# A change to a kernel

A Trainium2 kernel in raw Bass. Each change is traced through the code before it is run; then its result is given, and at the end why.

## The inputs

From the reference program:

~~~python
kernel_name = 'mk_conv_preact_d2_conv_nchw64_20f656'
~~~

The reference program's inputs, by name, type and shape:

~~~text
x: float32 [8, 64, 256, 256]
L0_conv_conv1_w: float32 [64, 64, 1, 1]
L0_conv_conv1_b: float32 [64]
L0_conv_dw1_w: float32 [64, 1, 1, 1]
L0_conv_dw1_b: float32 [64]
L0_conv_dw2_w: float32 [64, 1, 3, 3]
L0_conv_dw2_b: float32 [64]
L0_conv_dw3_w: float32 [64, 1, 5, 5]
L0_conv_dw3_b: float32 [64]
L0_conv_pw_w: float32 [64, 192, 1, 1]
L0_conv_pw_b: float32 [64]
L0_conv_ca_w1: float32 [8, 64, 1, 1]
L0_conv_ca_w2: float32 [64, 8, 1, 1]
L0_conv_sa_w: float32 [1, 2, 7, 7]
L0_conv_sa_b: float32 [1]
L0_conv_gn_g: float32 [64]
L0_conv_gn_b: float32 [64]
L1_conv_w_hidden: float32 [304, 64]
L1_conv_w_dw: float32 [304, 1, 3, 3]
L1_conv_w_proj: float32 [64, 228]
L1_conv_fft_param: float32 [76, 1, 1, 8, 5]
L1_conv_ln1_w: float32 [76]
L1_conv_ln1_b: float32 [76]
L1_conv_ln2_w: float32 [76]
L1_conv_ln2_b: float32 [76]
L1_conv_ln3_w: float32 [76]
L1_conv_ln3_b: float32 [76]
~~~

## The kernel

This version passes the check below. Parts that the changes do not touch are left out, as marked.

~~~python
import concourse.bass as bass
from concourse import mybir
from concourse.alu_op_type import AluOpType as ALU
from contextlib import ExitStack
F32 = mybir.dt.float32
ACT = mybir.ActivationFunctionType
AX = mybir.AxisListType
C, H, W = 64, 256, 256
# ... lines 9 to 14 stand in the diff
P = 8
NF = P * (P // 2 + 1)
NF2 = 2 * NF
BLK = 4
SBN = BLK * E
NSB = (H // P) * (W // (16 * BLK))
PROWS = H // P
SBROW = NSB // PROWS
LBODY = 8
# ... lines 24 to 28 left out
def build(nc, B, io, out):
    ctx = ExitStack()
    with ctx:
        def sb(name, shape):
            return ctx.enter_context(nc.sbuf_tensor(name, shape, F32))
        def sem(name):
            return ctx.enter_context(nc.semaphore(name))
# ... lines 36 to 49 stand in the diff
        avg2, avg8, avgq, swapq = (consts[:, 130 + 128 * k:258 + 128 * k] for k in range(4))
        ones_row = sb("ones_row", [1, 128])
        W1 = sb("W1", [128, 128])
        cols = sb("cols", [128, 64])
        b1 = cols[:, 0:1]
        cbias = cols[:, 1:2]
        gn_g, gn_b = cols[:, 2:3], cols[:, 3:4]
# ... lines 57 to 62 left out
        stats = sb("stats", [128, UNITS, 6])
# ... lines 64 to 68 left out
        WP = sb("WP", [128, 3, C])
        FR = sb("FR", [128, NF2])
        FI = sb("FI", [128, NF2])
        GR = sb("GR", [NF2, 128])
        GI = sb("GI", [NF2, 128])
        hring = work[:, 0:HR * 260].rearrange("p (r w) -> p r w", w=260)
        yring = work[:, 2080:2080 + 4 * 512].rearrange("p (k n) -> p k n", k=4)
# ... lines 76 to 89 stand in the diff
            a = arena[0:parts, used[0]:used[0] + n]
            used[0] += n
            return a
        xraw = carve(128, 2 * P * W).rearrange("p (a r w) -> p a r w", a=2, w=W)
        ynorm = carve(128, 2 * 2 * (W + 2) * P).rearrange("p (k a w r) -> p k a w r", k=2, a=2, r=P)
        stage = carve(128, P * W).rearrange("p (r w) -> p r w", w=W)
        ostage = (stage[0:64], stage[64:128])
        hdw = carve(128, 4 * BLK * E4).rearrange("p (k b n) -> p k b n", k=4, b=BLK)
# ... lines 98 to 111 left out
        cat = carve(128, 2 * BLK * E4).rearrange("p (k b n) -> p k b n", k=2, b=BLK)
# ... lines 113 to 119 left out
        dwc = carve(128, 35)
# ... lines 121 to 130 left out
        psum = ctx.enter_context(nc.psum_tensor("psum", [128, 8, 512], F32))
        def bank(k):
            return psum[:, k, :]
# ... lines 134 to 145 left out
        gn = sem("gn_small")
        gmm = sem("gn_matmul")
        gact = sem("gn_act")
# ... lines 149 to 155 stand in the diff
        zs_done = sem("z_plus_y")
        img_done = sem("h_image")
        red_done = sem("h_reduced")
        cp_done = sem("scaled_copy")
        tr_done = sem("transposed")
        map_done = sem("maps_done")
        sac_done = sem("sa_conv")
# ... lines 163 to 175 stand in the diff
        xp_done = sem("patch_rows_loaded")
        yp_done = sem("patch_rows_normalised")
        conv_done = sem("conv_done")
# ... lines 179 to 194 left out
        amp_done = sem("amplitudes")
# ... lines 196 to 204 left out
        vcp_done = sem("vv_in_cat")
        cat_done = sem("cat_done")
        proj_done = sem("proj_done")
# ... lines 208 to 211 left out
        def unit(t):
            return img[:, bass.ds(2 * t, 2), :]
        def pairs(a):
# ... lines 215 to 229 stand in the diff
        G_V, G_A, G_M = 26, 5, 10
        rows3 = (128, 128, E4 - 256)
        def tuse(m, s, k):
# ... lines 233 to 261 left out
        def _(sp):
            sp.wait_ge(memset_done, 1)
            for dst, src in loads:
                sp.dma_start(dst, src).then_inc(loaded, 16)
            sp.wait_ge(wp4_done, 1)
            for dst, src in packs:
                sp.dma_start(dst, src).then_inc(packed, 16)
            sp.wait_ge(setup_done, 1)
            sp.dma_start(band7d, band7_new.rearrange("p n u -> p (n u)")).then_inc(band_stored, 16)
            sp.wait_ge(band_stored, 16)
            sp.wait_ge(packed, 16 * len(packs))
            sp.sem_inc(image_done, 1)
            with sp.Fori(0, B) as b:
                sp.wait_ge(image_done, b + 1)
                xv = x_in[bass.ds(b, 1)].rearrange("o c (i q) w -> (o q) c i w", q=2)
                def load_x(i):
                    for k in range(4):
                        for q in range(2):
                            sp.dma_start(img[64 * q:64 * q + 64, bass.ds(i * 32 + 8 * k, 8), :],
                                         xv[q, :, bass.ds(i * 32 + 8 * k, 8), :]).then_inc(x_in_sems[k], 16)
                load_x(0)
                with sp.Fori(1, N_CHUNKS // 4) as i:
                    sp.wait_ge(stat_done, b * UNITS + i * 16)
                    load_x(i)
                sp.wait_ge(red_done, b * UNITS + UNITS)
                sp.dma_start(band7.rearrange("p n u -> p (n u)"), band7d).then_inc(band_loaded, 16)
                x1v = x1d[bass.ds(b, 1), :, 1:H + 1, :].rearrange("o c (i q) w -> (o q) c i w", q=2)
                def load_again(j, k):
                    for q in range(2):
# ... lines 291 to 314 stand in the diff
                sp.wait_ge(pad_stored, b * 32 + 32)
                sp.wait_ge(ln_ready, b + 1)
                sv = x1d[bass.ds(b, 1)].rearrange("o c r w -> (o c) r w")
                ov = out[bass.ds(b, 1)].rearrange("o c r w -> (o c) r w")
                def load_rows(j):
                    for half, a, dy in ((0, 0, 0), (1, 0, 1), (0, 1, 2), (1, 1, 2)):
                        sp.dma_start(xraw[64 * half:64 * half + 64, a],
                                     sv[:, bass.ds(j * 8 + dy, 8), :]).then_inc(xp_done, 16)
                def store_rows(j, k):
                    sp.wait_ge(res_done, b * NSB + j * SBROW + SBROW)
                    sp.dma_start(ov[:, bass.ds(j * 8, 8), :], ostage[k]).then_inc(st_sems[k], 16)
                def load_residual(j, k):
                    sp.dma_start(ostage[k], sv[:, bass.ds(j * 8 + 1, 8), :]).then_inc(os_sems[k], 16)
# ... lines 328 to 330 left out
                sp.wait_ge(yp_done, b * PROWS + 1)
                load_rows(1)
                with sp.Fori(1, PROWS // 2) as i:
                    for k in range(2):
                        sp.wait_ge(yp_done, b * PROWS + i * 2 + k)
                        load_rows(i * 2 + k)
                        store_rows(i * 2 + (k - 2), k)
                        sp.wait_ge(st_sems[k], b * 256 + i * 16)
# ... lines 339 to 345 left out
        def _(pe):
            mm = nc.tensor.matmul
            pe.wait_ge(loaded, 16 * len(loads))
            pe.wait_ge(memset_done, 2)
            for q in range(2):
                for j in range(3):
                    last = mm(psum[64 * q:64 * q + 64, 0, 0:1], pwT[0:64, j, :], dbc[0:64, j:j + 1],
# ... lines 353 to 360 left out
            with pe.Fori(0, B) as b:
                pe.wait_ge(image_done, b + 1)
                def stat(matrix, rhs, need):
                    pe.wait_ge(gn, b * G_V + need)
                    mm(psum[:, 7, 0:1], matrix, rhs, start=True, stop=True).then_inc(gmm, 1)
# ... lines 366 to 368 left out
                def convs(m, s, g):
                    if s < N0:
# ... lines 371 to 373 left out
                        mm(bank(s % 2), W1[:, :], yring[:, s % 4, :], start=True, stop=True).then_inc(c1_done, 1)
# ... lines 375 to 377 left out
                    pe.wait_ge(h_done, b * UNITS + (m if t < N0 - 1 else m - 1))
                    if t >= 2:
                        pe.wait_ge(z_done, b * UNITS + m - 3)
                    if t == N0 - 1:
# ... lines 382 to 389 stand in the diff
                        else:
# ... lines 391 to 398 stand in the diff
                pe.wait_ge(gn, b * G_V + 10)
                mm(psum[0:8, 7, 0:2], caw1[:, :], cols[:, 26:28], start=True, stop=True).then_inc(gmm, 1)
                pe.wait_ge(gact, b * G_A + 2)
                mm(psum[:, 7, 0:2], caw2[:, :], cols[0:8, 28:30], start=True, stop=True).then_inc(gmm, 1)
                def transposes(m, s, g):
                    pe.wait_ge(cp_done, b * UNITS + m + 1)
                    if s >= 2:
                        pe.wait_ge(map_done, b * UNITS + m - 1)
                    for r in range(2):
                        for hf in range(2):
                            last = mm(psum[:, 2 * (s % 2) + r, 130 * hf:130 * hf + 130],
                                      cring[:, s % 2, 256 * r + 128 * hf:256 * r + 128 * hf + 128],
                                      diag130, start=True, stop=True)
                    last.then_inc(tr_done, 1)
# ... lines 413 to 415 left out
                for ho in range(2):
                    hi = 1 - ho
                    p0, u0 = (96, 96) if hi == 1 else (0, 256)
                    for n in range(14):
                        a, dy = n // 7, n % 7
                        mm(psum[:, 4, 256 * ho:256 * ho + 256], band7[:, n, 128 - BAND_LO:256 - BAND_LO],
                           maps[:, a, ho, dy:dy + H], start=(n == 0), stop=(n == 13))
                    for n in range(14):
                        a, dy = n // 7, n % 7
                        last = mm(psum[p0:p0 + 32, 4, 256 * ho:256 * ho + 256],
                                  band7[:, n, u0 - BAND_LO:u0 + 32 - BAND_LO],
                                  maps[:, a, hi, dy:dy + H], start=False, stop=(n == 13), skip_group_check=True)
# ... lines 428 to 439 stand in the diff
                stat(avg8, mean_col, 12)
                stat(avg8, var_col, 15)
# ... lines 442 to 444 left out
                def idft(n, t):
                    pe.wait_ge(outs_done, b * NSB + n + 1)
                    for j in range(3):
# ... lines 448 to 451 left out
                        mm(o, GI[:, :], outs[:, 2 * j + 1, :], start=False, stop=True).then_inc(idft_done, 1)
                def conv(n, t, row):
                    k = (t // SBROW) % 2
                    if t % SBROW == 0:
                        pe.wait_ge(yp_done, b * PROWS + row + 1)
# ... lines 457 to 475 left out
                def transpose_cat(n, t, m, s):
# ... lines 477 to 481 left out
                    for k, rows in enumerate(rows3):
                        for q in range(BLK):
                            last = nc.tensor.transpose(psum[0:rows, 2 + k, 128 * q:128 * q + 128],
                                                       cat[:, t % 2, q, 128 * k:128 * k + rows], ident)
                        last.then_inc(dft_done, 1)
                def project(n, t, m, s):
                    pe.wait_ge(ft_done, b * USES + (use(m, s, 3) if s < NSB else tuse(m, s, 2)) + 1)
                    for k, rows in enumerate(rows3):
                        last = mm(psum[0:64, 2, :], WP[0:rows, k, :], catT[0:rows, k, :],
                                  start=(k == 0), stop=(k == 2))
                    last.then_inc(proj_done, 1)
# ... lines 493 to 505 left out
        def _(act):
            fn = nc.scalar.activation
            with act.Fori(0, B) as b:
                act.wait_ge(image_done, b + 1)
                def root(k, need):
                    act.wait_ge(gn, b * G_V + need)
                    fn(cols[:, 22:23], cols[:, 21:22], ACT.Sqrt).then_inc(gact, 1)
                root(1, 5)
                def silus(m, s, g):
                    if s < N0:
# ... lines 516 to 532 stand in the diff
                            put(far, 1, 2 * s - 1)
                        else:
                            fn(far[64:128, 0:1, 2:2 + W], c1[64:128, 1:2, :], ACT.Silu, bias=b1[64:128])
                        put(far, 0, 2 * s + 1).then_inc(h_done, 1)
                    if 3 <= s < N0 + 3:
                        t = s - 3
                        act.wait_ge(c5_done, b * UNITS + m - 2)
                        if t >= 2:
                            act.wait_ge(img_done, b * UNITS + m - 4)
                        fn(zring[:, t % 2, :], bank(2 + t % 2), ACT.Silu, bias=cbias).then_inc(z_done, 1)
                    if s >= 4:
                        act.wait_ge(zs_done, b * UNITS + m - 3)
                        fn(unit(m - 4), pairs(zring[:, (s - 4) % 2, :]), ACT.Silu).then_inc(img_done, 1)
                bodies(act, silus, N0, 4, BODY)
                act.wait_ge(gmm, b * G_M + 5)
                fn(cols[0:8, 28:30], psum[0:8, 7, 0:2], ACT.Relu).then_inc(gact, 1)
                act.wait_ge(gn, b * G_V + 11)
                ca = cols[:, 31:32]
# ... lines 551 to 560 stand in the diff
                act.wait_ge(sa_done, b + 1)
                def sa_rows(m, s, g):
                    if s >= 2:
                        act.wait_ge(sab_done, b * UNITS + m - 1)
                    fn(saring[:, s % 2],
                       bc(sa[:, :, bass.ds(m * 4, 4)], 64), ACT.Copy).then_inc(sar_done, 1)
                bodies(act, sa_rows, N0, 0, BODY)
# ... lines 568 to 576 stand in the diff
                act.wait_ge(ln_ready, b + 1)
                def evacuate(n, t, q):
                    act.wait_ge(conv_done, b * 4 * NSB + 4 * n + (q + 1))
                    if t >= 4 and q == 0:
                        act.wait_ge(vv_done, b * NSB + n - 3)
                        act.wait_ge(vcp_done, b * NSB + n - 3)
                    fn(hdw[:, t % 4, q, :], psum[:, q % 2, 0:E4], ACT.Copy).then_inc(hdw_done, 1)
                def layer1(m, s, g):
                    n, t, k = m - 1, s - 1, (s - 1) % 2
                    new, old = 0 <= t < NSB, 3 <= s < NSB + 3
                    rbase, lbase = b * 3 * NSB + 3 * n, b * 3 * NSB + 3 * m - 9
                    if new:
                        act.wait_ge(vpar_done, b * NSB + n + 1)
                        act.wait_ge(qk_done, b * NSB + n + 1)
                        if t >= 1:
                            act.wait_ge(n2_done, b * NSB + n)
# ... lines 593 to 598 stand in the diff
                            act.wait_ge(dev_done, lbase + (j + 1))
                            if s >= 4 and j == 0:
                                act.wait_ge(var_done, b * 2 * NSB + 2 * m - 7)
                            fn(devsq[:, j], dev[:, (s - 3) % 2, j], ACT.Square).then_inc(dsq_done, 1)
                    if s < NSB:
                        evacuate(m, s, 2)
                    if new:
                        act.wait_ge(guard_done, b * NSB + n + 1)
                        fn(mask[:, 0:6, :], gspec, ACT.Square)
# ... lines 608 to 618 stand in the diff
                            if s >= 5 and c == 0:
                                act.wait_ge(proj_done, b * NSB + m - 4)
                            fn(catT[0:rows, c, :], psum[0:rows, 2 + c, :], ACT.Copy).then_inc(ft_done, 1)
                    if s < NSB:
                        if s >= 2:
                            act.wait_ge(guard_done, b * NSB + m - 1)
                        for c in range(6):
                            act.wait_ge(dft_done, b * USES + use(m, s, c) + 1)
                            fn(spec[:, s % 2, (0, 1, 2, 3, 6, 7)[c], :], psum[0:NF2, 2 + c % 3, 0:SBN],
                               ACT.Copy).then_inc(ft_done, 1)
                    if new:
# ... lines 630 to 632 left out
                        fn(lnn[:, :, :], n2[:, :, :], ACT.Ln, scale=65536.0).then_inc(rs_act, 1)
                    if old:
# ... lines 635 to 637 left out
                        fn(lnst[:, 2, :], lnst[:, 1, :], ACT.Ln).then_inc(lr_act, 1)
                    if old:
                        act.wait_ge(lr_act, lbase + 1)
                        fn(lnst[:, 3, :], lnst[:, 2, :], ACT.Exp, scale=-0.5).then_inc(lr_act, 1)
                        act.wait_ge(lr_act, lbase + 2)
                        fn(lnst[:, 4, :], lnst[:, 3, :], ACT.Square).then_inc(lr_act, 1)
                    if new:
# ... lines 645 to 647 left out
                        fn(r0[:, :, :], lnn[:, :, :], ACT.Exp, scale=-0.5, bias=half_ln[0:NF2]).then_inc(rs_act, 1)
                        act.wait_ge(rs_act, rbase + 2)
                        fn(lnn[:, :, :], r0[:, :, :], ACT.Square).then_inc(rs_act, 1)
                bodies(act, layer1, NSB, 4, LBODY)
        @block.gpsimd
# ... lines 653 to 658 stand in the diff
                    if 3 <= s < NSB + 3:
                        pool.wait_ge(dsq_done, b * 3 * NSB + 3 * m - 6)
                        for j in range(3):
                            last = tt(dev[:, (s - 3) % 2, j], dev[:, (s - 3) % 2, j], hdw[:, (s - 3) % 4, :, 3 * E:E4], ALU.mult)
                        last.then_inc(vv_done, 1)
                    if 0 <= t < NSB:
# ... lines 665 to 669 left out
                        tt(prod[:, 3, :], gspec[:, 0, :], gspec[:, 3, :], ALU.mult).then_inc(sprod_done, 1)
# ... lines 671 to 674 left out
                        tt(cross[:, t % 2, 1, :], prod[:, 2, :], prod[:, 3, :], ALU.subtract).then_inc(cross_done, 1)
# ... lines 676 to 679 left out
                        tt(n2[:, :, :], sv[:, :, 0, :], sv[:, :, 1, :], ALU.add).then_inc(n2_done, 1)
# ... lines 681 to 695 left out
        def _(dve):
# ... lines 697 to 719 left out
            for tap in range(9):
                at = (tap // 3 + 1) * 5 + tap % 3 + 1
                v.scalar_tensor_tensor(dense5[:, at, :], pwT[:, 1, :], dwc[:, 1 + tap:2 + tap],
                                       dense5[:, at, :], ALU.mult, ALU.add)
            link(v.memset(padrow[:, :], 0.0))
            link(v.scalar_tensor_tensor(dense5[:, 12, :], pwT[:, 0, :], dwc[:, 0:1],
                                        dense5[:, 12, :], ALU.mult, ALU.add))
            for part, qi, e in ((0, 0, 0), (0, 1, 0), (1, 0, 1), (1, 1, -1)):
                for qo in range(2):
# ... lines 729 to 737 stand in the diff
                                                 saw[:, 7 * n + dx:7 * n + dx + 1], band7_new[:, n, :],
                                                 ALU.mult, ALU.add)
                link(ins)
            for dx in range(3):
                for q in range(2):
                    v.tensor_tensor(WA[64 * q:64 * q + 64, dx, :], whT[64 * q:64 * q + 64],
                                    wdb[64 * q:64 * q + 64, 3 * q + dx, :], ALU.mult)
# ... lines 745 to 757 left out
            with dve.Fori(0, B) as b:
                dve.wait_ge(image_done, b + 1)
                at = [0]
                def small(ins):
                    at[0] += 1
                    ins.then_inc(gn, 1)
                    dve.wait_ge(gn, b * G_V + at[0])
                def group_norm(st, mm0, acts):
                    v.memset(cols[:, 45:46], 0.0)
                    small(v.bn_aggr(cols[:, 16:18], st))
                    dve.wait_ge(gmm, b * G_M + mm0 + 1)
                    small(v.tensor_copy(cols[:, 18:19], psum[:, 7, 0:1]))
                    small(v.tensor_tensor(cols[:, 19:20], cols[:, 16:17], cols[:, 18:19], ALU.subtract))
                    small(v.scalar_tensor_tensor(cols[:, 20:21], cols[:, 19:20], cols[:, 19:20],
                                                 cols[:, 17:18], ALU.mult, ALU.add))
                    dve.wait_ge(gmm, b * G_M + mm0 + 2)
# ... lines 774 to 780 stand in the diff
                v.memset(far[0:64, 0, 2:2 + W], 0.0)
                with dve.Fori(0, N_CHUNKS // 4) as i:
                    for k in range(4):
                        dve.wait_ge(x_in_sems[k], b * 128 + i * 32 + 32)
                        for u in range(4):
                            t = i * 16 + (4 * k + u)
                            v.bn_stats(stats[:, bass.ds(t, 1), :],
                                       img[:, bass.ds(t * 2, 2), :]).then_inc(stat_done, 1)
                dve.wait_ge(stat_done, b * UNITS + UNITS)
                group_norm(stats[:, :, :], 0, 1)
                mean, rstd, ca = cols[:, 18:19], cols[:, 23:24], cols[:, 31:32]
                def mix(m, s, g):
                    if s < N0:
                        if s >= 4:
                            dve.wait_ge(c1_done, b * UNITS + m - 3)
                            dve.wait_ge(zs_done, b * UNITS + m - 3)
                        v.tensor_scalar(pairs(yring[:, s % 4, :]), unit(m), mean, rstd,
# ... lines 798 to 804 stand in the diff
                    if 2 <= s < N0 + 2:
                        t = s - 2
# ... lines 807 to 824 stand in the diff
                        v.tensor_reduce(sms[:, bass.ds(m - 5, 1)], unit(m - 5), AX.XY,
                                        ALU.add).then_inc(red_done, 1)
                bodies(dve, mix, N0, 5, BODY)
                dve.wait_ge(red_done, b * UNITS + UNITS)
                small(v.tensor_reduce(cols[:, 24:25], sms[:, :], AX.X, ALU.add))
                small(v.tensor_reduce(cols[:, 25:26], mxs[:, :], AX.X, ALU.max))
# ... lines 831 to 838 left out
                def reduce_maps(m, s, g):
                    dve.wait_ge(tr_done, b * UNITS + m + 1)
                    for r in range(2):
                        o = psum[:, 2 * (s % 2) + r, 0:260].rearrange("p (h n) -> p h n", h=2)
                        rows = bass.ds(m * 4 + (2 * r + 3), 2)
                        v.tensor_reduce(maps[:, 1, :, rows], o[:, :, 0:128].rearrange("p h (q c) -> p h q c", q=2),
                                        AX.X, ALU.max)
                        last = v.tensor_copy(maps[:, 0, :, rows], o[:, :, 128:130])
                    last.then_inc(map_done, 1)
# ... lines 848 to 874 stand in the diff
                for k in range(2):
                    v.memset(ynorm[:, k, 0, 0:1, :], 0.0)
                    v.memset(ynorm[:, k, 0, W + 1:W + 2, :], 0.0)
                    v.memset(ynorm[0:64, k, 1, 0:1, :], 0.0)
                    v.memset(ynorm[0:64, k, 1, W + 1:W + 2, :], 0.0)
                    last = v.memset(ynorm[64:128, k, 1, W:W + 2, :], 0.0)
                last.then_inc(ln_ready, 1)
                def guard(n, t):
                    k = t % 2
                    dve.wait_ge(abs_done, b * NSB + n + 1)
                    v.tensor_scalar(mask, mask, THR, BIG, ALU.is_ge, ALU.mult).then_inc(mask_done, 1)
# ... lines 886 to 893 left out
                    v.scalar_tensor_tensor(gv[:, k].rearrange(flat), mask[:, 6:8, :].rearrange(flat), THR,
                                           spec[:, k, 6:8, :].rearrange(flat), ALU.add, ALU.max).then_inc(guard_done, 1)
                def newton(n, t):
                    dve.wait_ge(rs_act, b * 3 * NSB + 3 * n + 3)
                    v.scalar_tensor_tensor(lnn[:, :, :], lnn[:, :, :], -0.5, n2[:, :, :],
                                           ALU.mult, ALU.mult).then_inc(rs_dve, 1)
                    dve.wait_ge(rs_dve, b * 2 * NSB + 2 * n + 1)
                    v.scalar_tensor_tensor(roots, lnn[:, :, :], 1.5, r0[:, :, :],
                                           ALU.add, ALU.mult).then_inc(rs_dve, 1)
# ... lines 903 to 908 stand in the diff
                    v.tensor_tensor(amps[:, 2, :], mags[:, 0, :], roots[:, 3, :], ALU.mult).then_inc(amp_done, 1)
                def spectra(n, t):
                    dve.wait_ge(amp_done, b * NSB + n + 1)
# ... lines 912 to 914 left out
                    for j, (amp, z) in enumerate(((1, cross[:, t % 2]), (2, gv[:, t % 2]), (0, cross[:, t % 2]))):
                        last = v.tensor_tensor(outs[:, 2 * j:2 * j + 2, :], z[:, 0:2, :],
                                               amps[:, amp, :].unsqueeze(1).to_broadcast([NF2, 2, SBN]), ALU.mult)
                    last.then_inc(outs_done, 1)
                def deviations(n, t):
                    if t >= 2:
                        dve.wait_ge(cat_done, b * NSB + n - 1)
                    for j in range(3):
                        dve.wait_ge(idft_done, b * 3 * NSB + 3 * n + (j + 1))
                        o = psum[:, 5 + j, 0:SBN].rearrange("p (b e) -> p b e", e=E)
                        v.tensor_reduce(lnst[:, 6, 4 * j:4 * j + 4], o, AX.X, ALU.add).then_inc(sum_done, 1)
                        dve.wait_ge(sum_done, b * 3 * NSB + 3 * n + (j + 1))
                        v.scalar_tensor_tensor(dev[:, t % 2, j], bc(lnst[:, 6, 4 * j:4 * j + 4], E), -1.0 / E, o,
                                               ALU.mult, ALU.add).then_inc(dev_done, 1)
                def variances(n, t):
                    dve.wait_ge(dsq_done, b * 3 * NSB + 3 * n + 3)
                    v.tensor_reduce(lnst[:, 0, :], devsq.rearrange("p j b e -> p (j b) e"), AX.X,
                                    ALU.add).then_inc(var_done, 1)
# ... lines 933 to 935 left out
                def normalised(n, t):
# ... lines 937 to 946 left out
                    for j in range(3):
                        last = v.tensor_tensor(cat[:, t % 2, :, E * j:E * j + E], dev[:, t % 2, j],
                                               bc(lnst[:, 7, 4 * j:4 * j + 4], E), ALU.mult)
                    last.then_inc(cat_done, 1)
                def residual1(n, t, loads_):
# ... lines 952 to 957 left out
                    v.tensor_tensor(o, o, psum[0:64, 2, :].rearrange("p (w r) -> p r w", r=P),
                                    ALU.add).then_inc(res_done, 1)
                def normalise_rows(row, k, part):
                    if part == 0:
                        dve.wait_ge(xp_done, b * 64 * PROWS + row * 64 + 64)
                        if not isinstance(row, int) or row >= 2:
                            dve.wait_ge(conv_done, b * 4 * NSB + row * 16 - 16)
# ... lines 965 to 969 left out
                def layer1(m, s, g):
# ... lines 971 to 973 left out
                    if s % SBROW >= 1 and s < NSB - SBROW:
                        row = m // SBROW if isinstance(m, int) else g * 2 + (s % LBODY) // SBROW
                        normalise_rows(row + 1, (s // SBROW + 1) % 2, s % SBROW - 1)
                    if s >= 5:
                        residual1(m - 5, s - 5, (m - 5) // 8 + 1 if isinstance(m, int) else g + (s % LBODY >= 5))
                    if 3 <= s < NSB + 3:
                        deviations(m - 3, s - 3)
                    if 4 <= s < NSB + 4:
# ... lines 982 to 991 stand in the diff
    import numpy as np
    f = np.float32
# ... lines 994 to 1019 left out
def kernel(**inputs):
# ... lines 1021 to 1026 left out
    laid = dict(
# ... lines 1028 to 1031 left out
        dwc=np.concatenate([g[L0 + f"dw{k}_w"].reshape(C, -1) for k in (1, 2, 3)], 1),
# ... lines 1033 to 1054 left out
~~~

## The check

Each version is built for the chip and then run in the instruction-level simulator with its race detector on. The run must end, and the outputs must be finite and agree with the reference within bounds. A version can fail by a data race, a semaphore race, a deadlock, NaN or inf, wrong values, a read of memory that it has not written, or a refusal by the build. The simulator fills memory that was never written with NaN and refuses most reads of bytes that still belong to an earlier tile. The race detector takes semaphore waits and drains, with what follows from them, as order. Queue order serves between TensorE's matmuls and transposes, except in the row-tile case below; on another engine it does not order a compute instruction's write after an earlier compute instruction's read, whatever the distance. It also counts as data races, when nothing orders them, two engines on one PSUM bank and 32-partition quadrant, reads included; two matmuls from different row tiles of one tiling mode into one bank and quadrant; and two Pool instructions in which different Q7 cores both read or both write the same 16 partitions, the cores being counted from each operand's start partition. A wait on an engine's compute instruction covers its earlier compute instructions. Most reads of SBUF or PSUM bytes last written under another tensor's name are refused, padding included.

## Change 1, to the kernel above

~~~diff
--- before.py
+++ after.py
@@ -9,6 +9,7 @@
 RP = H // 2
 UNITS = RP // 2
 BODY = 4
+TAPS = 9
 HR = 8
 E = 76
 E4 = 4 * E
@@ -36,14 +37,14 @@
         x_in = io["x"]
         band7d = nc.dram_tensor("band7_scratch", (128, 14 * BAND_N), F32).ap()
         x1d = nc.dram_tensor("x1_scratch", (B, C, H + 2, W), F32).ap()
-        WORK = 10800
+        WORK = 12612
         AREA = 46200
         arena = sb("arena", [128, AREA])
         img = arena[:, 0:RP * W].rearrange("p (r w) -> p r w", w=W)
         work = arena[:, RP * W:RP * W + WORK]
         K5 = sb("K5", [128, 2, 5, 128])
         PW5 = sb("PW5", [128, 128])
-        far_w = sb("far_w", [128, 5])
+        tap_w = sb("tap_w", [128, TAPS])
         consts = sb("consts", [128, 130 + 4 * 128])
         diag130 = consts[:, 0:130]
         ident = consts[:, 0:128]
@@ -76,14 +77,15 @@
         zring = work[:, 4128:4128 + 2 * 512].rearrange("p (k n) -> p k n", k=2)
         near = work[:, 5300:5300 + HR * 260].rearrange("p (r w) -> p r w", w=260)
         far = work[:, 7400:7400 + HR * 260].rearrange("p (r w) -> p r w", w=260)
-        fsum = work[:, 9500:9500 + 2 * 512].rearrange("p (k n) -> p k n", k=2)
+        swap = work[:, 10532:10532 + HR * 260].rearrange("p (r w) -> p r w", w=260)
+        tapsum = work[:, 9500:9500 + 2 * 512].rearrange("p (k n) -> p k n", k=2)
         cring = work[:, 0:2 * 512].rearrange("p (k n) -> p k n", k=2)
         saring = work[:, 2600:2600 + 2 * 512].rearrange("p (k h r c) -> p k h r c", k=2, h=2, r=4)
         band7 = work[:, 2600:2600 + 14 * BAND_N].rearrange("p (n u) -> p n u", n=14)
         maps = work[:, 1040:1040 + 4 * (H + 6)].rearrange("p (a h r) -> p a h r", a=2, h=2)
         sa = work[:, 2088:2088 + 2 * H].rearrange("p (h r) -> p h r", h=2)
-        xring = work[:, 0:2 * 2048].rearrange("p (k n) -> p k n", k=2)
-        gring = work[:, 4096:4096 + 2 * 512].rearrange("p (k n) -> p k n", k=2)
+        xring = work[:, 1600:1600 + 4 * 2048].rearrange("p (k n) -> p k n", k=4)
+        gring = work[:, 9792:9792 + 4 * 512].rearrange("p (k n) -> p k n", k=4)
         padrow = sb("padrow", [64, W])
         used = [0]
         def carve(parts, n):
@@ -149,7 +151,7 @@
         y_done = sem("y_done")
         c1_done = sem("conv1_done")
         h_done = sem("h_done")
-        far_done = sem("far_taps")
+        taps_done = sem("depthwise_taps")
         edge_done = sem("zeros_below")
         c5_done = sem("conv5_done")
         z_done = sem("z_done")
@@ -163,13 +165,14 @@
         sa_done = sem("sa_done")
         sar_done = sem("sa_rows")
         sab_done = sem("sa_broadcast")
-        out2_done = sem("sa_ca_h")
+        ca_done = sem("ca_h_odd")
+        out2_done = (sem("sa_ca_h_even"), sem("sa_ca_h_odd"))
         st2_done = sem("out_stats")
-        xr_sems = [sem(f"x_again{k}") for k in range(2)]
+        xr_sems = [sem(f"x_again{k}") for k in range(4)]
         gs_done = sem("gn_silu")
-        x1_done = sem("x1_done")
+        x1_done = (sem("x1_even"), sem("x1_odd"))
         st3_done = sem("x1_stats")
-        x1_stored = [sem(f"x1_stored{k}") for k in range(2)]
+        x1_stored = [sem(f"x1_stored{k}") for k in range(4)]
         pad_done = sem("pad_row")
         pad_stored = sem("pad_stored")
         ln_ready = sem("layer1_ready")
@@ -215,15 +218,16 @@
             return a.rearrange("p (r w) -> p r w", w=W)
         def bc(a, n):
             return a.unsqueeze(len(a.shape)).to_broadcast(list(a.shape) + [n])
-        def bodies(eng, step, n_steps, lag, size, last=0):
-            for m in range(PEEL):
+        def bodies(eng, step, n_steps, lag, size, last=0, peel=8):
+            for m in range(peel):
                 step(m, m, m // size)
-            with eng.Fori(PEEL // size, (n_steps - last) // size) as i:
+            with eng.Fori(peel // size, (n_steps - last) // size) as i:
                 for u in range(size):
-                    step(i * size + u, PEEL + u, i)
+                    step(i * size + u, peel + u, i)
             for m in range(n_steps - last, n_steps + lag):
                 step(m, m, m // size)
-        PEEL = 8
+        def pair_of(m, s, g, size):
+            return m // 2 if isinstance(m, int) else g * (size // 2) + s % size // 2
         N0 = UNITS
         N_CHUNKS = RP // 8
         USES = 9 * NSB
@@ -291,24 +295,29 @@
                         sp.dma_start(pairs(xring[64 * q:64 * q + 64, k, :]),
                                      xv[q, :, bass.ds(j * 8, 8), :]).then_inc(xr_sems[k], 16)
                 def store_x1(j, k):
-                    sp.wait_ge(x1_done, b * UNITS + j * 4 + 4)
+                    for par in range(2):
+                        sp.wait_ge(x1_done[par], b * (UNITS // 2) + j * 2 + 2)
                     for q in range(2):
                         sp.dma_start(x1v[q, :, bass.ds(j * 8, 8), :],
                                      pairs(xring[64 * q:64 * q + 64, k, :])).then_inc(x1_stored[k], 16)
-                sp.wait_ge(out2_done, b * UNITS + UNITS)
-                load_again(0, 0)
-                load_again(1, 1)
-                with sp.Fori(0, N_CHUNKS // 2 - 1) as i:
-                    for k in range(2):
-                        store_x1(i * 2 + k, k)
-                        sp.wait_ge(st3_done, b * UNITS + i * 8 + (4 * k + 4))
-                        sp.wait_ge(x1_stored[k], b * 256 + i * 32 + 32)
-                        load_again(i * 2 + (k + 2), k)
-                for k in range(2):
-                    store_x1(N_CHUNKS - 2 + k, k)
+                sp.wait_ge(sac_done, b + 1)
+                for j in range(3):
+                    load_again(j, j + 1)
+                for par in range(2):
+                    sp.wait_ge(out2_done[par], b * (UNITS // 2) + UNITS // 2)
+                load_again(3, 0)
+                with sp.Fori(0, N_CHUNKS // 4 - 1) as i:
+                    for j in range(4):
+                        k = (j + 1) % 4
+                        store_x1(i * 4 + j, k)
+                        sp.wait_ge(st3_done, b * UNITS + i * 16 + (4 * j + 4))
+                        sp.wait_ge(x1_stored[k], b * 128 + i * 32 + 32)
+                        load_again(i * 4 + (j + 4), k)
+                for j in range(4):
+                    store_x1(N_CHUNKS - 4 + j, (j + 1) % 4)
                 sp.wait_ge(pad_done, b + 1)
-                for k in range(2):
-                    sp.wait_ge(x1_stored[k], b * 256 + 256)
+                for k in range(4):
+                    sp.wait_ge(x1_stored[k], b * 128 + 128)
                 for r in (H + 1, 0):
                     sp.dma_start(x1d[bass.ds(b, 1), :, r:r + 1, :].rearrange("o c r w -> (o c) (r w)"),
                                  padrow[:, :]).then_inc(pad_stored, 16)
@@ -382,8 +391,8 @@
                         pe.wait_ge(edge_done, b + 1)
                     o = psum[:, 2 + t % 2, :]
                     at, above = (2 * t) % HR, (2 * t + 1) % HR
-                    for dx in range(5):
-                        mm(o, K5[:, 0, dx, :], hring[:, at:at + 2, dx:dx + W], start=(dx == 0), stop=False)
+                    for dx in (1, 2, 3):
+                        mm(o, K5[:, 0, dx, :], hring[:, at:at + 2, dx:dx + W], start=(dx == 1), stop=False)
                     for dx in range(5):
                         if above < HR - 1:
                             mm(o, K5[:, 1, dx, :], near[:, above:above + 2, dx:dx + W], start=False, stop=False)
@@ -391,8 +400,8 @@
                             for r, place in ((0, HR - 1), (1, 0)):
                                 mm(o[:, 256 * r:256 * r + 256], K5[:, 1, dx, :], near[:, place, dx:dx + W],
                                    start=False, stop=False, skip_group_check=True)
-                    pe.wait_ge(far_done, b * 5 * UNITS + 5 * m - 5)
-                    mm(o, PW5[:, :], fsum[:, t % 2, :], start=False, stop=True).then_inc(c5_done, 1)
+                    pe.wait_ge(taps_done, b * TAPS * UNITS + TAPS * m - TAPS)
+                    mm(o, PW5[:, :], tapsum[:, t % 2, :], start=False, stop=True).then_inc(c5_done, 1)
                 bodies(pe, convs, N0, 2, BODY)
                 stat(avgq, cols[:, 24:25], 8)
                 stat(swapq, cols[:, 25:26], 9)
@@ -428,12 +437,12 @@
                 last.then_inc(sac_done, 1)
                 def spread(m, s, g):
                     pe.wait_ge(sar_done, b * UNITS + m + 1)
-                    if s >= 2:
-                        pe.wait_ge(out2_done, b * UNITS + m - 1)
+                    if s >= 4:
+                        pe.wait_ge(out2_done[s % 2], b * (UNITS // 2) + pair_of(m, s, g, BODY) - 1)
                     for r in range(2):
                         for hf in range(2):
                             last = nc.tensor.transpose(
-                                psum[:, 5 + s % 2, 256 * r + 128 * hf:256 * r + 128 * hf + 128],
+                                psum[:, s % 4, 256 * r + 128 * hf:256 * r + 128 * hf + 128],
                                 saring[:, s % 2, hf, 2 * r:2 * r + 2, :].rearrange("p q c -> p (q c)"), ident)
                     last.then_inc(sab_done, 1)
                 bodies(pe, spread, N0, 0, BODY)
@@ -516,17 +525,20 @@
                         act.wait_ge(c1_done, b * UNITS + m + 1)
                         if s >= 4:
                             act.wait_ge(c5_done, b * UNITS + m - 2)
-                            act.wait_ge(far_done, b * 5 * UNITS + 5 * m - 10)
+                            act.wait_ge(taps_done, b * TAPS * UNITS + TAPS * m - 2 * TAPS)
                         c1 = pairs(bank(s % 2))
-                        def put(ring, q, at):
+                        def put(ring, q, at, to=None):
+                            to = q if to is None else to
                             for r0_, n in ((0, 2),) if at % HR < HR - 1 else ((0, 1), (1, 1)):
                                 slot = (at + r0_) % HR
                                 half = slice(64 * q, 64 * q + 64)
-                                i = fn(ring[half, slot:slot + n, 2:2 + W], c1[half, r0_:r0_ + n, :],
+                                i = fn(ring[64 * to:64 * to + 64, slot:slot + n, 2:2 + W], c1[half, r0_:r0_ + n, :],
                                        ACT.Silu, bias=b1[half])
                             return i
                         r = (2 * s) % HR
                         fn(hring[:, r:r + 2, 2:2 + W], c1, ACT.Silu, bias=b1)
+                        put(swap, 0, 2 * s, 1)
+                        put(swap, 1, 2 * s, 0)
                         put(near, 0, 2 * s)
                         put(near, 1, 2 * s + 2)
                         if s > 0:
@@ -551,10 +563,16 @@
                 fn(ca, cols[:, 30:31], ACT.Silu).then_inc(gact, 1)
                 act.wait_ge(gact, b * G_A + 3)
                 def scaled(m, s, g):
-                    if s >= 2:
-                        act.wait_ge(tr_done, b * UNITS + m - 1)
-                    fn(pairs(cring[:, s % 2, :]), unit(m), ACT.Copy, scale=ca).then_inc(cp_done, 1)
-                bodies(act, scaled, N0, 0, BODY)
+                    odd = s >= 2 and s % 2 == 0
+                    if odd:
+                        act.wait_ge(cp_done, b * UNITS + m)
+                    if s < N0:
+                        if s >= 2:
+                            act.wait_ge(tr_done, b * UNITS + m - 1)
+                        fn(pairs(cring[:, s % 2, :]), unit(m), ACT.Copy, scale=ca).then_inc(cp_done, 1)
+                    if odd:
+                        fn(unit(m - 1), unit(m - 1), ACT.Copy, scale=ca).then_inc(ca_done, 1)
+                bodies(act, scaled, N0, 1, BODY)
                 act.wait_ge(sac_done, b + 1)
                 fn(sa[:, :, :], psum[:, 4, :].rearrange("p (h n) -> p h n", h=2), ACT.Silu,
                    bias=sa_b).then_inc(sa_done, 1)
@@ -568,9 +586,9 @@
                 root(4, 16)
                 act.wait_ge(gn, b * G_V + 20)
                 def gn_silu(m, s, g):
-                    if s >= 2:
-                        act.wait_ge(x1_done, b * UNITS + m - 1)
-                    fn(pairs(gring[:, s % 2, :]), unit(m), ACT.Silu, bias=cols[:, 34:35],
+                    if s >= 4:
+                        act.wait_ge(x1_done[s % 2], b * (UNITS // 2) + pair_of(m, s, g, BODY) - 1)
+                    fn(pairs(gring[:, s % 4, :]), unit(m), ACT.Silu, bias=cols[:, 34:35],
                        scale=cols[:, 32:33]).then_inc(gs_done, 1)
                 bodies(act, gn_silu, N0, 0, BODY)
                 root(5, 25)
@@ -593,6 +611,12 @@
                         fn(mask, spec[:, k], ACT.Abs).then_inc(abs_done, 1)
                     if s < NSB:
                         evacuate(m, s, 0)
+                    if old:
+                        if s >= 5:
+                            act.wait_ge(proj_done, b * NSB + m - 4)
+                        fn(cat[:, (s - 3) % 2, :, 3 * E:E4], hdw[:, (s - 3) % 4, :, 3 * E:E4],
+                           ACT.Copy).then_inc(vcp_done, 1)
+                    if s < NSB:
                         evacuate(m, s, 1)
                     if old:
                         for j in range(3):
@@ -608,11 +632,6 @@
                         fn(mask[:, 6:8, :], gv[:, k], ACT.Square).then_inc(sq_done, 1)
                     if s < NSB:
                         evacuate(m, s, 3)
-                    if old:
-                        if s >= 5:
-                            act.wait_ge(proj_done, b * NSB + m - 4)
-                        fn(cat[:, (s - 3) % 2, :, 3 * E:E4], hdw[:, (s - 3) % 4, :, 3 * E:E4],
-                           ACT.Copy).then_inc(vcp_done, 1)
                     if s >= 4:
                         for c, rows in enumerate(rows3):
                             act.wait_ge(dft_done, b * USES + tuse(m, s, c) + 1)
@@ -653,6 +672,28 @@
         def _(pool):
             tt = nc.gpsimd.tensor_tensor
             with pool.Fori(0, B) as b:
+                def z_plus_y(m, s, g):
+                    t = s - 3
+                    if t >= 0:
+                        pool.wait_ge(z_done, b * UNITS + m - 2)
+                        tt(zring[:, t % 2, :], zring[:, t % 2, :], yring[:, t % 4, :],
+                           ALU.add).then_inc(zs_done, 1)
+                bodies(pool, z_plus_y, N0, 3, BODY)
+                def apply(m, s, g):
+                    if s % 2 == 1:
+                        pool.wait_ge(ca_done, b * (UNITS // 2) + pair_of(m, s, g, BODY) + 1)
+                        pool.wait_ge(sab_done, b * UNITS + m + 1)
+                        tt(unit(m), unit(m), pairs(bank(s % 4)), ALU.mult).then_inc(out2_done[1], 1)
+                bodies(pool, apply, N0, 0, BODY)
+                def residual0(m, s, g):
+                    if s % 2 == 1:
+                        t = s % 16
+                        if t % 4 == 1:
+                            pool.wait_ge(xr_sems[(t // 4 + 1) % 4], b * 128 + g * 32 + 32)
+                        pool.wait_ge(gs_done, b * UNITS + m + 1)
+                        xs = xring[:, (t // 4 + 1) % 4, 512 * (t % 4):512 * (t % 4) + 512]
+                        tt(xs, xs, gring[:, s % 4, :], ALU.add).then_inc(x1_done[1], 1)
+                bodies(pool, residual0, N0, 0, 16, peel=16)
                 pool.wait_ge(ln_ready, b + 1)
                 def layer1(m, s, g):
                     n, t = m - 1, s - 1
@@ -729,9 +770,13 @@
                     dy = 2 * e + qi - qo
                     v.tensor_copy(K5[64 * qi:64 * qi + 64, part, :, 64 * qo:64 * qo + 64],
                                   dense5[64 * qi:64 * qi + 64, 5 * (dy + 2):5 * (dy + 2) + 5, :])
-            for q, row in ((0, 0), (1, 4)):
+            for q, row, other in ((0, 0, 3), (1, 4, 1)):
                 v.tensor_copy(PW5[64 * q:64 * q + 64, 64 * q:64 * q + 64], pwT[64 * q:64 * q + 64, 2, :])
-                v.tensor_copy(far_w[64 * q:64 * q + 64, :], dwc[64 * q:64 * q + 64, 10 + 5 * row:15 + 5 * row])
+                half = slice(64 * q, 64 * q + 64)
+                v.tensor_copy(tap_w[half, 0:5], dwc[half, 10 + 5 * row:15 + 5 * row])
+                for k, dx in enumerate((0, 4)):
+                    v.tensor_copy(tap_w[half, 5 + k:6 + k], dwc[half, 20 + dx:21 + dx])
+                    v.tensor_copy(tap_w[half, 7 + k:8 + k], dwc[half, 10 + 5 * other + dx:11 + 5 * other + dx])
             for dx in range(7):
                 for n in range(14):
                     ins = v.scalar_tensor_tensor(band7_new[:, n, :], bands[:, dx:dx + BAND_N],
@@ -774,7 +819,7 @@
                     small(v.tensor_scalar(cols[:, 21:22], psum[:, 7, 0:1], GN_EPS, None, ALU.add))
                     dve.wait_ge(gact, b * G_A + acts)
                     small(v.reciprocal(cols[:, 23:24], cols[:, 22:23]))
-                for ring in (hring, near, far):
+                for ring in (hring, near, far, swap):
                     v.memset(ring[:, :, 0:2], 0.0)
                     v.memset(ring[:, :, 258:260], 0.0)
                 v.memset(near[64:128, 1, 2:2 + W], 0.0)
@@ -798,7 +843,7 @@
                                         ALU.subtract, ALU.mult).then_inc(y_done, 1)
                     if s == N0:
                         dve.wait_ge(c5_done, b * UNITS + N0 - 4)
-                        dve.wait_ge(far_done, b * 5 * UNITS + 5 * (N0 - 4))
+                        dve.wait_ge(taps_done, b * TAPS * UNITS + TAPS * (N0 - 4))
                         v.memset(near[0:64, RP % HR, 2:2 + W], 0.0)
                         v.memset(far[64:128, (RP - 1) % HR, 2:2 + W], 0.0).then_inc(edge_done, 1)
                         dve.wait_ge(edge_done, b + 1)
@@ -807,18 +852,18 @@
                         dve.wait_ge(h_done, b * UNITS + (m if t < N0 - 1 else m - 1))
                         if t >= 2:
                             dve.wait_ge(c5_done, b * UNITS + m - 3)
-                        o = fsum[:, t % 2, :].rearrange("p (r w) -> p r w", w=W)
+                        o = tapsum[:, t % 2, :].rearrange("p (r w) -> p r w", w=W)
                         at = (2 * t) % HR
-                        v.tensor_scalar(o, far[:, at:at + 2, 0:W], far_w[:, 0:1], None, ALU.mult).then_inc(far_done, 1)
-                        for dx in range(1, 5):
-                            dve.wait_ge(far_done, b * 5 * UNITS + 5 * m - 10 + dx)
-                            v.scalar_tensor_tensor(o, far[:, at:at + 2, dx:dx + W], far_w[:, dx:dx + 1], o,
-                                                   ALU.mult, ALU.add).then_inc(far_done, 1)
-                    if 3 <= s < N0 + 3:
-                        t = s - 3
-                        dve.wait_ge(z_done, b * UNITS + m - 2)
-                        v.tensor_tensor(zring[:, t % 2, :], zring[:, t % 2, :], yring[:, t % 4, :],
-                                        ALU.add).then_inc(zs_done, 1)
+                        taps = ([(far, dx) for dx in range(5)] + [(hring, dx) for dx in (0, 4)]
+                                + [(swap, dx) for dx in (0, 4)])
+                        for k, (ring, dx) in enumerate(taps):
+                            rows = ring[:, at:at + 2, dx:dx + W]
+                            if k == 0:
+                                i = v.tensor_scalar(o, rows, tap_w[:, 0:1], None, ALU.mult)
+                            else:
+                                dve.wait_ge(taps_done, b * TAPS * UNITS + TAPS * m - 2 * TAPS + k)
+                                i = v.scalar_tensor_tensor(o, rows, tap_w[:, k:k + 1], o, ALU.mult, ALU.add)
+                            i.then_inc(taps_done, 1)
                     if s >= 5:
                         dve.wait_ge(img_done, b * UNITS + m - 4)
                         v.tensor_reduce(mxs[:, bass.ds(m - 5, 1)], unit(m - 5), AX.XY, ALU.max)
@@ -848,27 +893,34 @@
                 bodies(dve, reduce_maps, N0, 0, BODY)
                 dve.wait_ge(gact, b * G_A + 3)
                 def apply(m, s, g):
-                    dve.wait_ge(sab_done, b * UNITS + m + 1)
-                    v.scalar_tensor_tensor(unit(m), unit(m), ca, pairs(psum[:, 5 + s % 2, :]),
-                                           ALU.mult, ALU.mult).then_inc(out2_done, 1)
-                    dve.wait_ge(out2_done, b * UNITS + m + 1)
-                    v.bn_stats(stats[:, bass.ds(m, 1), :], unit(m)).then_inc(st2_done, 1)
-                bodies(dve, apply, N0, 0, BODY)
+                    half = b * (UNITS // 2) + pair_of(m, s, g, BODY)
+                    if s < N0 and s % 2 == 0:
+                        dve.wait_ge(sab_done, b * UNITS + m + 1)
+                        v.scalar_tensor_tensor(unit(m), unit(m), ca, pairs(bank(s % 4)),
+                                               ALU.mult, ALU.mult).then_inc(out2_done[0], 1)
+                    if s >= 1:
+                        dve.wait_ge(out2_done[(s - 1) % 2], half + s % 2)
+                        v.bn_stats(stats[:, bass.ds(m - 1, 1), :], unit(m - 1)).then_inc(st2_done, 1)
+                bodies(dve, apply, N0, 1, BODY)
                 dve.wait_ge(st2_done, b * UNITS + UNITS)
                 group_norm(stats[:, :, :], 6, 4)
                 small(v.tensor_tensor(cols[:, 32:33], cols[:, 23:24], gn_g, ALU.mult))
                 small(v.tensor_tensor(cols[:, 33:34], cols[:, 18:19], cols[:, 32:33], ALU.mult))
                 small(v.tensor_tensor(cols[:, 34:35], gn_b, cols[:, 33:34], ALU.subtract))
+                def x_unit(s):
+                    t = s % 16
+                    return xring[:, (t // 4 + 1) % 4, 512 * (t % 4):512 * (t % 4) + 512]
                 def residual0(m, s, g):
-                    t = s % 8
-                    if t % 4 == 0:
-                        dve.wait_ge(xr_sems[t // 4], b * 256 + g * 32 + 32)
-                    dve.wait_ge(gs_done, b * UNITS + m + 1)
-                    xs = xring[:, t // 4, 512 * (t % 4):512 * (t % 4) + 512]
-                    v.tensor_tensor(xs, xs, gring[:, s % 2, :], ALU.add).then_inc(x1_done, 1)
-                    dve.wait_ge(x1_done, b * UNITS + m + 1)
-                    v.bn_stats(stats[:, bass.ds(m, 1), :], xs).then_inc(st3_done, 1)
-                bodies(dve, residual0, N0, 0, 8)
+                    half = b * (UNITS // 2) + pair_of(m, s, g, 16)
+                    if s < N0 and s % 2 == 0:
+                        if s % 4 == 0:
+                            dve.wait_ge(xr_sems[(s // 4 + 1) % 4], b * 128 + g * 32 + 32)
+                        dve.wait_ge(gs_done, b * UNITS + m + 1)
+                        v.tensor_tensor(x_unit(s), x_unit(s), gring[:, s % 4, :], ALU.add).then_inc(x1_done[0], 1)
+                    if s >= 1:
+                        dve.wait_ge(x1_done[(s - 1) % 2], half + s % 2)
+                        v.bn_stats(stats[:, bass.ds(m - 1, 1), :], x_unit(s - 1)).then_inc(st3_done, 1)
+                bodies(dve, residual0, N0, 1, 16, peel=16)
                 dve.wait_ge(st3_done, b * UNITS + UNITS)
                 group_norm(stats[:, :, :], 8, 5)
                 v.tensor_copy(padrow[:, :], mean[0:64].to_broadcast([64, W])).then_inc(pad_done, 1)
@@ -903,6 +955,7 @@
                     dve.wait_ge(rs_dve, b * 2 * NSB + 2 * n + 2)
                     v.tensor_tensor(mags[:, 0:2, :], n2[:, 2:4, :], roots[:, 2:4, :], ALU.mult)
                     v.tensor_tensor(mags[:, 2, :], roots[:, 0, :], roots[:, 1, :], ALU.mult).then_inc(mag_done, 1)
+                def amplitudes(n, t):
                     dve.wait_ge(mag_done, b * NSB + n + 1)
                     v.tensor_tensor(amps[:, 0:2, :], mags[:, 0:2, :],
                                     mags[:, 2, :].unsqueeze(1).to_broadcast([NF2, 2, SBN]), ALU.mult)
@@ -982,10 +1035,12 @@
                         normalised(m - 4, s - 4)
                     if 1 <= s < NSB + 1:
                         guard(m - 1, s - 1)
+                    if 2 <= s < NSB + 2:
+                        newton(m - 2, s - 2)
                     if 3 <= s < NSB + 3:
                         variances(m - 3, s - 3)
                     if 2 <= s < NSB + 2:
-                        newton(m - 2, s - 2)
+                        amplitudes(m - 2, s - 2)
                         spectra(m - 2, s - 2)
                 bodies(dve, layer1, NSB, 5, LBODY, LBODY)
 def constants():
~~~

### Trace

1. The diff, hunk by hunk.
- Constants: `TAPS = 9`.
- Memory: `WORK` 10800 to 12612; `far_w` [128,5] becomes `tap_w` [128,9].
- Rings: adds `swap`; renames `fsum` to `tapsum`; `xring` and `gring` get 4 slots at new offsets.
- Semaphores: `far_done` becomes `taps_done`; `out2_done` and `x1_done` become pairs; `ca_done` is new; `xr_sems` and `x1_stored` become 4.
- `bodies` gets `peel`; `pair_of` is new.
- SP: the x reload and x1 store run over four slots.
- PE: part 0 of the convolution keeps dx 1..3; `spread` writes banks 0..3.
- ACT: fills `swap`, scales odd units by `ca`, uses four `gring` slots, and copies vv into `cat` earlier.
- Pool: gains `z_plus_y`, `apply` and `residual0`.
- DVE: `tap_w` set-up, nine taps, even units only in `apply` and `residual0`, `newton` split into `newton` and `amplitudes`.

2. Space in the arena. `img` takes RP*W = 128*256 = 32768 words; 32768 + 12612 = 45380, below `AREA = 46200`. `swap` covers 10532..12612, exactly the end of `work`; `tapsum` covers 9500..10524 and `far` ends at 9480. `AREA` does not change and `tap_w` adds 16 bytes per partition. No overlap among the rings live in the mix.

3. Later reuse of `work`. `xring` slot k is 1600+2048k: slot 0 is 1600..3648, slots 1..3 are 3648..9792. `gring` is 9792..11840. Slot 0 lies over `maps`, `sa` and `saring`; slots 1..3 lie over the tail of `band7`. Could a reload overwrite `band7` while TensorE reads it? `load_again(j, j + 1)` follows `sp.wait_ge(sac_done, b + 1)`, which the last of those matmuls increments. Slot 0 is loaded only after both `out2_done` waits, which sit behind every transpose of `saring`. These are ordered.

4. Tap arithmetic. Part 0 of `K5` uses dy = qi − qo: row 2 for the same half, row 3 for output half 0 from half 1, row 1 for output half 1 from half 0. `tap_w[half, 5 + k]` takes `dwc[20 + dx]`, which is row 2. The `other` values 3 and 1 match too. `put(swap, 1, 2 * s, 0)` moves half 1 into half 0. With dx 0 and 4 removed from TensorE's part 0, each product is counted once. `start=(dx == 1)` is the first matmul of the group, so it carries the clear.

5. Tap counts. DVE works on unit m−2; nine increments a unit give 9(m−2) before it. Tap k waits for `TAPS * m - 2 * TAPS + k`: at m = 2, k = 1 that is 1, and at m = 50, k = 8 it is 440 after 432 + 8 increments. PE's `TAPS * m - TAPS` at m = 2 is 9, all of unit 0. ACT at m = 4 waits for 18, units 0 and 1, before writing rows 0..1 of `hring` and `swap`, last read for unit 0. `swap`'s padding columns are zeroed with the other rings. The counts hold.

6. `z_plus_y` on Pool: `tt(zring[:, t % 2, :], zring[:, t % 2, :], yring[:, t % 4, :], ALU.add)`. `zring` and `yring` are parts of `work`, hence SBUF, a legal place for Pool. The wait `z_done >= m - 2` covers unit m−3. DVE's `zs_done >= m - 3` before rewriting `yring` at m = 4 asks for 1, which Pool gives after unit 0. No cycle shows in these lines.

7. `apply` on Pool:
`tt(unit(m), unit(m), pairs(bank(s % 4)), ALU.mult).then_inc(out2_done[1], 1)`.
What memory is the second input in? `tt = nc.gpsimd.tensor_tensor`, and `bank` is
`def bank(k): return psum[:, k, :]`, with `psum = ctx.enter_context(nc.psum_tensor("psum", [128, 8, 512], F32))`. `pairs` only rearranges its argument. So at s = 1 the instruction reads PSUM bank 1, at s = 3 bank 3, and in the loop the same two banks for every odd unit. The Trainium skill's PSUM page says GpSimd has no path to PSUM in either direction and that a GpSimd operation with a PSUM operand fails the back end's verifier. Could an SBUF copy stand between? `spread` writes `psum[:, s % 4, ...]` by a transpose, and the printed lines hold no copy of it into SBUF; `sab_done` is incremented by that transpose itself. So the operand is PSUM on every odd unit, and `bodies(pool, apply, N0, 0, BODY)` emits it unconditionally.

8. The counts around `apply`. `spread` at s = 4 waits `out2_done[0] >= 1`, which is unit 0; at s = 5 it waits for `out2_done[1] >= 1`, which is unit 1. ACT scales odd units: s = 2 gives unit 1, s = 128 gives unit 127, 64 increments of `ca_done`; Pool's last wait is 63 + 1 = 64. DVE's `bn_stats` at s = 1 waits `out2_done[0] >= 1`, at s = 2 `out2_done[1] >= 1`. The protocol is consistent; only the memory of the operand is at fault.

9. `residual0`. N_CHUNKS is 16, so each slot loads four chunks at 32 increments, 128 a pass, matching `b * 128 + g * 32 + 32` with size 16. Chunk 0 sits in slot 1, and unit 0's index `(0 // 4 + 1) % 4` is 1; units 12..15 use slot 0, loaded by `load_again(3, 0)`. Pool's `tt(xs, xs, gring...)` reads SBUF only. ACT at s = 4 waits for `x1_done[0] >= 1`, freeing slot 0 of `gring`. This part closes.

10. Layer 1. The vv copy moves before `evacuate(m, s, 1)` with its own `proj_done >= m - 4`, and still follows `evacuate(m, s, 0)`. PE's order of `project` within a trip stands in left-out lines, so a new cycle can be neither shown nor ruled out. `amplitudes` waits on `mag_done` as before, with `variances` now between; `dsq_done` comes from the ACT block before the roots.

11. Weighing. The forecast is a refusal: Pool's `apply` names a PSUM bank as an input, which does not depend on any schedule and comes at build, before a race or a value could be observed. The unseen order in step 10 is only possible, and would be met later. All other counts traced agree.

Verdict before the run: the build refuses it (chance of passing: 3 in 100).

### Result

The version was refused by the build.

~~~text
ValueError: I-6215 (InstTensorTensor): ins[1], tensor 'psum', is in PSUM, which the Pool engine (nc.gpsimd) cannot read or write, and the compiler refuses it. Issue this instruction on nc.vector or nc.scalar, or give it a tensor in SBUF
  line 671, in build: @block.gpsimd
  line 687, in _: bodies(pool, apply, N0, 0, BODY)
  line 223, in bodies: step(m, m, m // size)
  line 686, in apply: tt(unit(m), unit(m), pairs(bank(s % 4)), ALU.mult).then_inc(out2_done[1], 1)
~~~

## Trying a fix

Step 7 found this fault: line 686 gives Pool's InstTensorTensor `ins[1]` from tensor 'psum', as I-6215 reports. A repair can supply `apply` with an SBUF copy; ScalarE can make it beside `sa_rows`, in odd slots of the still idle `gring`, keeping the multiply on Pool.

~~~diff
--- before.py
+++ after.py
@@ -167,4 +167,5 @@
         sab_done = sem("sa_broadcast")
         ca_done = sem("ca_h_odd")
+        sae_done = sem("sa_odd_in_sbuf")
         out2_done = (sem("sa_ca_h_even"), sem("sa_ca_h_odd"))
         st2_done = sem("out_stats")
@@ -579,9 +580,13 @@
                 act.wait_ge(sa_done, b + 1)
                 def sa_rows(m, s, g):
-                    if s >= 2:
-                        act.wait_ge(sab_done, b * UNITS + m - 1)
-                    fn(saring[:, s % 2],
-                       bc(sa[:, :, bass.ds(m * 4, 4)], 64), ACT.Copy).then_inc(sar_done, 1)
-                bodies(act, sa_rows, N0, 0, BODY)
+                    if s < N0:
+                        if s >= 2:
+                            act.wait_ge(sab_done, b * UNITS + m - 1)
+                        fn(saring[:, s % 2],
+                           bc(sa[:, :, bass.ds(m * 4, 4)], 64), ACT.Copy).then_inc(sar_done, 1)
+                    if s >= 2 and s % 2 == 0:
+                        act.wait_ge(sab_done, b * UNITS + m)
+                        fn(gring[:, (s - 1) % 4, :], bank((s - 1) % 4), ACT.Copy).then_inc(sae_done, 1)
+                bodies(act, sa_rows, N0, 1, BODY)
                 root(4, 16)
                 act.wait_ge(gn, b * G_V + 20)
@@ -683,6 +688,6 @@
                     if s % 2 == 1:
                         pool.wait_ge(ca_done, b * (UNITS // 2) + pair_of(m, s, g, BODY) + 1)
-                        pool.wait_ge(sab_done, b * UNITS + m + 1)
-                        tt(unit(m), unit(m), pairs(bank(s % 4)), ALU.mult).then_inc(out2_done[1], 1)
+                        pool.wait_ge(sae_done, b * (UNITS // 2) + pair_of(m, s, g, BODY) + 1)
+                        tt(unit(m), unit(m), pairs(gring[:, s % 4, :]), ALU.mult).then_inc(out2_done[1], 1)
                 bodies(pool, apply, N0, 0, BODY)
                 def residual0(m, s, g):
~~~

Pool now reads only SBUF. PE rewrites an odd bank after `out2_done[1]`, hence after the copy and Pool's read, which also frees the `gring` slot. ScalarE makes 64 copies per image, matching Pool's last wait; `gring` at 9792..11840 misses the reloads and is refilled only after the statistics. The added copy waits form no visible cycle. The main risk is a fault that the refusal hid, most of all the vv copy's earlier `proj_done` wait, whose PE side is left out. Chance of passing: 77 in 100.

The patched version passed the check.

The run confirms that an SBUF copy for Pool's odd units satisfies the build and the check; the patched version was not run on a chip. The forecast's "64 copies per image" is false: `UNITS` is 64, so ScalarE makes 32, and Pool's last wait is 31 + 1 = 32. The patch cures the fault. It does not free an odd bank at `sae_done`: `spread` still waits for Pool's multiply, which also guards the `gring` slot.

## Why change 1 failed

The rule is the one that the Trainium skill's PSUM page gives: GpSimd cannot read or write PSUM. Before the change the same multiply was a `v.scalar_tensor_tensor` on DVE reading `psum[:, 5 + s % 2, :]`, and DVE is an engine that may read PSUM.

On a chip. The build refuses this version, so no program exists and nothing reaches a chip.

The trace in hindsight. The forecast was right, and step 7 decided it. One count in step 8 is false: `UNITS = RP // 2` is 64, so the last odd unit is 63, scaled at s = 64, and not unit 127 at s = 128; `ca_done` gets 32 increments a pass, not 64, and Pool's last wait is 31 + 1 = 32. The balance found there still holds, and the forecast does not rest on it. Step 3 rested on left-out lines for the extent of `band7`, since `BAND_N` is not printed, and step 10 left open the PE order around `project`. The refusal settles neither. The patched version keeps the reload slots and the earlier vv copy, so its pass shows that neither brings a race or a deadlock in that version in the simulator; it does not give the extent of `band7`.

To carry over. When a change moves an instruction to the Pool engine, trace every operand through its helpers to the tensor it names, and check that none is in PSUM.
